# A change to a kernel

A Trainium2 kernel in raw Bass. Each change is traced through the code before it is run; then its result is given, and at the end why.

## The inputs

From the reference program:

~~~python
kernel_name = 'mk_vit_tower_postln_d1_tok_img768_r4_7d75a7'
~~~

The reference program's inputs, by name, type and shape:

~~~text
x: float32 [64, 3, 224, 224]
L0_tok_cls_token: float32 [1, 1, 192]
L0_tok_W: float32 [192, 6912]
L0_tok_b: float32 [192]
L0_attn_W_attn: float32 [192, 576]
L0_attn_b_attn: float32 [576]
L0_attn_W_proj: float32 [192, 192]
L0_attn_b_proj: float32 [192]
L0_ffn_ln1_g: float32 [192]
L0_ffn_ln1_b: float32 [192]
L0_ffn_qkv_w: float32 [576, 192]
L0_ffn_proj_w: float32 [192, 192]
L0_ffn_proj_b: float32 [192]
L0_ffn_ln2_g: float32 [192]
L0_ffn_ln2_b: float32 [192]
L0_ffn_gate_w: float32 [8, 192]
L0_ffn_gate_b: float32 [8]
L0_ffn_w1: float32 [8, 768, 192]
L0_ffn_b1: float32 [8, 768]
L0_ffn_w2: float32 [8, 192, 768]
L0_ffn_b2: float32 [8, 192]
~~~

## The kernel

This version passes the check below. Parts that the changes do not touch are left out, as marked.

~~~python
from contextlib import ExitStack
import numpy as np
import concourse.bass as bass
from concourse import mybir
F32 = mybir.dt.float32
I32 = mybir.dt.int32
ALU = mybir.AluOpType
ACT = mybir.ActivationFunctionType
AX_X = mybir.AxisListType.X
P = 128
BATCH, CHANNELS, SIDE = 64, 3, 224
IMGS = BATCH * CHANNELS
HALF = SIDE // 2
CROP = 192
FREQ = CROP // 2 + 1
PAIR = 2 * FREQ
BINS = 16
BIN = CROP * CROP // BINS
CHUNKS = BIN // 2 // P
DIM = 192
SEQ = BINS + 1
# ... lines 22 to 27 left out
TOKENS = BATCH * SEQ
HEADS, HEAD = 12, 16
KH = DIM // 2
HPH = HEADS // 2
# ... lines 32 to 35 left out
LANE = P // LANES
HS = HPH * SEQ
SCALE = HEAD ** -0.5
EXPERTS, HIDDEN, TOPK = 8, 768, 2
HT = HIDDEN // P
REST = DIM - P
W1_COLS = HIDDEN + HIDDEN // 2 + HT
TT = -(-TOKENS // P)
TPAD = TT * P
TC = 3 * P
NC = TT // 3
MT = TOKENS * TOPK // P + EXPERTS - 1
SHARE_T = TT - 1
TAIL = TOKENS - SHARE_T * P
def constants():
    y = np.arange(HALF)[:, None] + 0.5
    k = np.arange(FREQ)[None, :]
    angle = 2.0 * np.pi * ((2 * y * k) % (2 * SIDE)) / (2 * SIDE)
    dft = np.concatenate([np.cos(angle), np.sin(angle)], 1).astype(np.float32)
    gy, gx = np.meshgrid(np.arange(CROP), np.arange(CROP), indexing="ij")
    dist = np.sqrt((gx - CROP / 2.0) ** 2 + (gy - CROP / 2.0) ** 2).reshape(-1)
    order = np.argsort(dist, kind="stable")
    ky, kx = (gy - CROP // 2).reshape(-1)[order], (gx - CROP // 2).reshape(-1)[order]
    rec = (np.abs(kx) * FREQ + np.abs(ky)).reshape(BINS, BIN)
    sign = (ky * kx < 0).astype(np.int64).reshape(BINS, BIN)
    axis = ((ky == 0) | (kx == 0)).reshape(BINS, BIN)
    first = np.append(2 * np.arange(BIN // 2 - 1) + 1, 0)
    second = np.append(2 * np.arange(BIN // 2 - 1) + 2, BIN - 1)
    fits = (rec[:, first] == rec[:, second]) & ((sign[:, first] != sign[:, second]) | axis[:, first])
    pairs = np.argsort(~fits.all(0), kind="stable")
# ... lines 66 to 70 left out
    index[patch_bin, patch_pair] = RECORDS + np.arange(len(patch_bin))
    swap = np.where(fits, sign[:, first], 0)
    by_step = lambda a: a.reshape(BINS // 2, 2, CHUNKS, P).transpose(3, 0, 2, 1).reshape(P, 2 * BINS // 2 * CHUNKS)
    patch_index = np.zeros((2, PATCHES * P), np.int64)
    patch_swap = np.zeros((2, PATCHES * P), np.int64)
    for n, at in enumerate((first, second)):
        patch_index[n, :len(patch_bin)] = rec[patch_bin, at[patch_pair]]
        patch_swap[n, :len(patch_bin)] = sign[patch_bin, at[patch_pair]]
    by_patch = lambda a: a.reshape(2, PATCHES, P).transpose(2, 1, 0).reshape(P, 2 * PATCHES)
    rank_row = np.concatenate([by_step(index), by_patch(patch_index)], 1).astype(np.int32)
    swap = np.concatenate([by_step(swap), by_patch(patch_swap)], 1)
    swaps = np.stack([swap, 1 - swap], 1).astype(np.float32)
    rank = np.stack([first, second]).reshape(2, CHUNKS, P)
    pos = np.arange(SEQ)[:, None].astype(np.float32)
    div = np.exp(np.arange(0, DIM, 2).astype(np.float32) * (-np.log(10000.0) / DIM))
# ... lines 86 to 88 left out
    lane, key = np.arange(P) % LANE, np.arange(SEQ)
    causal = np.where((lane[:, None] >= key[None, :]) | (lane[:, None] >= SEQ), 0.0, -1e30).astype(np.float32)
    spread = (lane[:, None] == np.arange(HS)[None, :] % SEQ).astype(np.float32)
    own_v = (np.arange(HS)[:, None] // SEQ == np.arange(DIM)[None, :] // HEAD % HPH).astype(np.float32)
    n = np.arange(P)
    e = np.arange(EXPERTS)
    return {"dft": dft, "rank_row": np.ascontiguousarray(rank_row), "swaps": swaps, "rank": rank, "causal": causal, "spread": spread, "own_v": own_v, "identity": np.eye(P, dtype=np.float32),
            "ring_pos": pe[1:].reshape(BINS // 2, 2, 1, DIM).repeat(BATCH, 2).transpose(1, 2, 0, 3).reshape(
                P, BINS // 2, DIM),
# ... lines 98 to 103 stand in the diff
def at_least(eng, sem, n):
    if not (isinstance(n, int) and n <= 0):
        eng.wait_ge(sem, n)
def pipeline(eng, step, first, loops, end):
# ... lines 108 to 117 left out
GROUPS = IMGS // G_IMGS
# ... lines 119 to 125 left out
PIECES = 8
PIECE = FREQ // PIECES
STORES = 16 * (PIECES + 2)
Y_RING, FOLD_RING, A_RING, UV_RING, SS_RING = 4, 2, 4, 2, 2
# ... lines 130 to 133 left out
def spectrum(nc, ctx, sem, xh, table, dft_in, power, w_tok, wt, wt_in, load_constants):
    sb = lambda name, shape, dt=F32: ctx.enter_context(nc.sbuf_tensor(name, shape, dt))
    R = power[0:FREQ].rearrange("p u (k s b) -> p u k s b", s=2, b=BATCH)
    img = sb("img", [HALF, Y_RING, 2, G_IMGS * SIDE])
    fold = sb("fold", [HALF, FOLD_RING, 2, G_IMGS * SIDE])
    dft = sb("dft", [HALF, PAIR])
# ... lines 140 to 144 left out
    ps1 = ctx.enter_context(nc.psum_tensor("ps1", [P, 2, 2, 512], F32))
    ps2 = ctx.enter_context(nc.psum_tensor("ps2", [P, 2, 2, 512], F32))
# ... lines 147 to 161 left out
    def program_sync(sp):
        sp.dma_start(dft[:, :], dft_in).then_inc(dft_in_s, 16)
        sp.sem_inc(root_room, R_GROUPS)
        def load(g, j):
            at_least(sp, fold_done, g - Y_RING + 1)
            at_least(sp, odd_fold, g - Y_RING + 1)
            sp.dma_start(img[:, j % Y_RING, :, :].rearrange("p h n -> p h n"),
                         xh[:, :, bass.ds(g * G_IMGS * SIDE, G_IMGS * SIDE)].rearrange("h p n -> p h n")
                         ).then_inc(img_in[j % Y_RING], 16)
# ... lines 171 to 180 left out
        at = Y_RING
        for p in range(PASSES - 1):
# ... lines 183 to 187 left out
            at = min(first + PIECES, GROUPS)
# ... lines 189 to 292 left out
    def program_vector(dve):
# ... lines 294 to 305 left out
        def combine(u, j):
# ... lines 307 to 311 left out
            for part, op in ((0, ALU.subtract), (1, ALU.add)):
# ... lines 313 to 325 left out
def tokens_of_rings(nc, ctx, sem, rank_row, swaps, index_in, a, table, raw, wt, wt_in, x_all, spare, W, xT, spectrum_done):
    ps = W["psum"]
    sb = lambda name, shape, dt=F32: ctx.enter_context(nc.sbuf_tensor(name, shape, dt))
    RING, SCALED, SWAPPED = 6, 3, 3
# ... lines 330 to 335 left out
    tok = x_all[:, 0:BINS // 2, :]
    batchT = sb("batchT", [KH + 1, 2, 2, P])
    in_x = x_all.rearrange("p t e -> p (t e)")
# ... lines 339 to 342 left out
    ring_pos = W["z"].rearrange("p t e -> p (t e)")[:, 0:BINS // 2 * DIM].rearrange("p (q e) -> p q e", e=DIM)
    b_tok = sb("b_tok", [P, DIM])
    cls = sb("cls", [BATCH, DIM])
    cls_pos = sb("cls_pos", [BATCH, DIM])
    gathered = [sem(f"gathered{i}") for i in range(RING)]
# ... lines 348 to 356 left out
    PAIRS = BINS // 2
    STEPS = PAIRS * CHUNKS
    PATCH_AT = 2
    def by_pairs(eng, step):
        def pair(q, jq):
# ... lines 362 to 368 stand in the diff
                         (cls[:, :], a["cls"].to_broadcast([BATCH, DIM])),
                         (cls_pos[:, :], a["cls_pos"].to_broadcast([BATCH, DIM]))):
            sp.dma_start(dst, src).then_inc(adds_in, 16)
        for t in range(PATCHES):
# ... lines 373 to 375 left out
        ones = a["all_ones"].rearrange("(h p) n -> h (p n)", h=2)[:, 0:xT.shape[2]]
        sp.dma_start(xT[KH:KH + 1], ones[None, :, :]).then_inc(W["pads_set"], 16)
        sp.wait_ge(cls_set, 2)
        sp.dma_start(raw.rearrange("(b s) e -> b s e", s=SEQ)[:, 0, :], cls[:, :]).then_inc(cls_stored, 16)
    def store_tokens(sp):
        sp.wait_ge(tok_out, PAIRS)
# ... lines 382 to 384 left out
    def program_pool(pool):
        pool.wait_ge(index_in, 32)
        spectrum_done(pool)
        def patch_ends():
            for t in range(PATCHES):
                for e in range(2):
                    pool.indirect_dma_start(
                        out=ends(t)[:, e, :], out_offset=None, in_=table[0:RECORDS, :],
                        in_offset=bass.IndirectOffsetOnAxis(
                            ap=rank_row[:, 2 * STEPS + 2 * t + e, None], axis=0)).then_inc(ends_in[t], 16)
        def step(n, j):
# ... lines 396 to 401 left out
            for half in range(2):
                pool.indirect_dma_start(
                    out=rows[:, j % RING, half, :], out_offset=None,
                    in_=table[0:RECORDS if j < PLAIN else ROWS, :],
                    in_offset=bass.IndirectOffsetOnAxis(ap=rank_row[:, 2 * j + half, None], axis=0)
                ).then_inc(gathered[j % RING], 16)
        for n in range(STEPS):
            step(n, n)
    def by_position(buf, first, count):
        return buf[0:KH, :, 0:TOKENS].rearrange("p h (b s) -> p h s b", s=SEQ)[:, :, bass.ds(first, count), :]
    def lanes_at(first, count):
        return xT[0:KH].rearrange("p h (b s) -> p h s b", s=LANE)[:, :, bass.ds(first, count), :]
    def program_tensor(pe):
        pe.wait_ge(wt_in, 16 * CHANNELS)
        def turn(b, j):
# ... lines 417 to 424 left out
            for h in range(2):
                last = pe.transpose(ps[0:KH, 2, h * P:h * P + rows_of], source[:, h * KH:(h + 1) * KH],
                                    W["identity"][0:rows_of, 0:rows_of])
            last.then_inc(turned, 1)
        def project(b, j):
            pe.wait_ge(batch_set, b + 1)
            at_least(pe, q_out, b)
            at_least(pe, k_out, 2 * b)
            n = BATCH if isinstance(b, int) and b == 0 else P
            for t in range(4):
                for h in range(2):
                    last = pe.matmul(ps[0:KH, 3 + t // 2, t % 2 * P:t % 2 * P + n], W["wqk"][0:KH + h, h, t * KH:(t + 1) * KH],
                                     batchT[0:KH + h, j % 2, h, 0:n], start=(h == 0), stop=(h == 1))
            last.then_inc(batch_mm, 1)
        def step(n, j, pair):
            q, chunk = j // CHUNKS, j % CHUNKS
            if q == 0 and chunk == CLS_TURN_AT:
# ... lines 442 to 449 stand in the diff
            for c in range(CHANNELS):
                for s in range(2):
                    last = pe.matmul(ps[:, q % 2, 0:DIM],
                                     points[:, j % SWAPPED, c, s].rearrange("p h b -> p (h b)"), wt[:, c, s, chunk, :],
                                     start=(chunk == 0 and c == 0 and s == 0),
                                     stop=(chunk == CHUNKS - 1 and c == CHANNELS - 1 and s == 1))
# ... lines 456 to 462 stand in the diff
        def batch_copies(b, j):
            if isinstance(b, int) and b == 0:
                act.wait_ge(W["in"], W["in_n"])
            cls_batch = isinstance(b, int) and b == 0
            first, count = (0, 1) if cls_batch else (2 * b - 1, 2)
            n = count * BATCH
            act.wait_ge(turned, b + 1)
            part = ps[0:KH, 2, 0:2 * P].rearrange("p (h n) -> p h n", h=2)[:, :, 0:n]
            act.activation(lanes_at(first, count), part.rearrange("p h (s b) -> p h s b", b=BATCH), ACT.Copy)
            at_least(act, batch_mm, b)
            act.activation(batchT[0:KH, j % 2, :, 0:n], part, ACT.Copy).then_inc(batch_set, 1)
        def batch_q(b, j):
            cls_batch = isinstance(b, int) and b == 0
            first, count = (0, 1) if cls_batch else (2 * b - 1, 2)
            n = count * BATCH
            act.wait_ge(batch_mm, b + 1)
            part = ps[0:KH, 3, 0:2 * P].rearrange("p (h n) -> p h n", h=2)[:, :, 0:n]
            act.activation(by_position(q_all, first, count), part.rearrange("p h (s b) -> p h s b", b=BATCH), ACT.Copy
                           ).then_inc(q_out, 1)
        def scale_ends(t):
            act.wait_ge(ends_in[t], 32)
            at_least(act, patch_done, 2 * (t - 1))
            for e in range(2):
                act.activation(ends_scaled[:, t % 2, e, :].rearrange("p (c b) -> p c b", c=CHANNELS),
                               ends(t)[:, e, :].rearrange("p (c s b) -> p c s b", c=CHANNELS, s=2)[:, :, 1, :],
                               ACT.Identity, scale=swaps[:, 0, 2 * STEPS + 2 * t + e, None]).then_inc(ends_scaled_done, 1)
        def step(n, j, pair):
# ... lines 490 to 492 left out
            act.wait_ge(gathered[j % RING], n // RING * 32 + 32)
            at_least(act, points_done, n - SCALED + 1)
            for half in range(2):
                last = act.activation(scaled[:, j % SCALED, half, :].rearrange("p (c s b) -> p c s b", c=CHANNELS, s=2),
                                      rows[:, j % RING, half, :].rearrange("p (c s b) -> p c s b", c=CHANNELS, s=2
                                                                           )[:, :, ::-1, :], ACT.Identity,
# ... lines 499 to 512 stand in the diff
        dve.memset(batchT[KH:KH + 1, :, 1, :], 1.0).then_inc(cls_set, 1)
        dve.wait_ge(index_in, 32)
        dve.wait_ge(W["in"], W["in_n"])
        dve.wait_ge(adds_in, 64)
        dve.tensor_tensor(cls[:, :], cls[:, :], cls_pos[:, :], ALU.add).then_inc(cls_set, 1)
        dve.tensor_tensor(ring_pos[:, :, :], ring_pos[:, :, :], b_tok[:, None, :].to_broadcast([P, BINS // 2, DIM]),
                          ALU.add).then_inc(adds_set, 1)
        dve.wait_ge(adds_set, 1)
        def finish(q, j):
            dve.wait_ge(points_used, (q + 1) * CHUNKS)
            dve.tensor_tensor(tok[:, bass.ds(q, 1), :], ps[:, j % 2, None, 0:DIM], ring_pos[:, bass.ds(q, 1), :], ALU.add
                              ).then_inc(tok_out, 1)
        def batch_k(b, h):
            cls_batch = isinstance(b, int) and b == 0
            first, count = (0, 1) if cls_batch else (2 * b - 1, 2)
            n = count * BATCH
            dve.wait_ge(batch_mm, b + 1)
            part = ps[0:KH, 4, h * P:h * P + n].rearrange("p (s b) -> p s b", b=BATCH)
            dve.tensor_tensor(by_position(k_own[:, h], first, count),
                              part[:, None, :, :].to_broadcast([KH, HPH, count, BATCH]),
                              W["own"][:, :, None, None].to_broadcast([KH, HPH, count, BATCH]), ALU.mult).then_inc(k_out, 1)
        def join_ends(t):
            at_least(dve, patch_stored[t % 2], t // 2 * 16)
            for e in range(2):
                dve.wait_ge(ends_scaled_done, 2 * t + e + 1)
                dve.scalar_tensor_tensor(
                    out=patch[:, t % 2, :, e, :],
                    in0=ends(t)[:, e, :].rearrange("p (c s b) -> p c s b", c=CHANNELS, s=2)[:, :, 0, :],
                    scalar=swaps[:, 1, 2 * STEPS + 2 * t + e, None],
                    in1=ends_scaled[:, t % 2, e, :].rearrange("p (c b) -> p c b", c=CHANNELS),
                    op0=ALU.mult, op1=ALU.add).then_inc(patch_done, 1)
        def step(n, j, pair):
# ... lines 545 to 549 left out
            for half in range(2):
                kept = rows[:, j % RING, half, :].rearrange("p (d b) -> p d b", b=BATCH)
                other = scaled[:, j % SCALED, half, :].rearrange("p (d b) -> p d b", b=BATCH)
                last = dve.scalar_tensor_tensor(out=points[:, j % SWAPPED].rearrange("p c s h b -> p (c s) h b")[:, :, half, :],
                                                in0=kept, scalar=swaps[:, 1, bass.ds(2 * n + half, 1)], in1=other,
                                                op0=ALU.mult, op1=ALU.add)
            last.then_inc(points_done, 1)
            q, chunk = j // CHUNKS, j % CHUNKS
# ... lines 558 to 570 stand in the diff
        eng.wait_ge(turned, PAIRS + 1)
    return program_sync, program_pool, program_tensor, program_scalar, program_vector, done, store_tokens
class Chain:
    def __init__(self, eng, sem, per):
        self.eng, self.sem, self.per = eng, sem, per
# ... lines 576 to 584 left out
def attention_buffers(sb, space):
    sizes = [AUNITS // 2 * UI * DIM, 2 * 2 * DIM, 4 * 2 * HEADS * SEQ, 2 * LANES * P, 2 * 2 * DIM]
    at = [sum(sizes[:n]) for n in range(6)]
    v_half = lambda buf: buf.rearrange("p (u r g e) -> p u r g e", u=AUNITS // 2, g=2, r=LANES)
    return {
        "v_own": [v_half(space[0:HS, at[0]:at[1]]), v_half(sb("v_own", [HS, sizes[0]])[:])],
        "v": space[:, at[1]:at[2]].rearrange("p (r n) -> p r n", r=2),
        "s": space[:, at[2]:at[3]].rearrange("p (r h t) -> p r h t", r=4, t=SEQ),
        "pT": space[0:HS, at[3]:at[4]].rearrange("p (r n) -> p r n", r=2),
        "o": space[:, at[4]:at[5]].rearrange("p (r h d) -> p r h d", r=2, d=HEAD),
# ... lines 595 to 601 left out
def inverse_root(pool, W, var, sem, done_before):
    pool.tensor_scalar(var, var, EPS, None, ALU.add).then_inc(sem, 1)
    pool.wait_ge(sem, done_before + 1)
    pool.tensor_tensor(var, var, W["minus_half"][:, :, None].to_broadcast([P, var.shape[1], 1]), ALU.pow
# ... lines 606 to 614 left out
def normalise(dve, c, x, mv, out, powed, sem):
    dve.wait_ge(powed, 2 * (c + 1))
    for t in range(c * 3, c * 3 + 3):
        last = dve.tensor_scalar(out[:, t, :], x[:, t, :], mv[:, t, 0:1], mv[:, t, 1:2], ALU.subtract, ALU.mult)
    last.then_inc(sem, 1)
def attention(sem, name, W, B, layer, raw, x_all, ready):
    S = lambda n: sem(f"{name}_{n}")
# ... lines 622 to 643 left out
    def lane_parts(c):
        at, end = c * TC, min((c + 1) * TC, TOKENS)
# ... lines 646 to 652 left out
    def qk_complete(eng):
        if L1:
            eng.wait_ge(q_act, NC * 2)
            eng.wait_ge(k_dve, NC * 2)
# ... lines 657 to 673 left out
    def program_sync(sp):
        if not L1:
            ready(sp)
            for c in range(NC):
                full = min((c + 1) * 3, TOKENS // P)
                sp.dma_start(x_all[:, c * 3:full, :],
                             raw[c * TC:full * P, :].rearrange("(t p) e -> p t e", p=P)).then_inc(raw_in[c], 16)
            sp.dma_start(x_all[0:TAIL, TT - 1, :], raw[SHARE_T * P:TOKENS, :]).then_inc(raw_in[NC - 1], 16)
        else:
            sp.wait_ge(sc_mm, G)
            for e in range(EXPERTS):
                sp.dma_start(W["w1_buf"][:, e], W["w1"][:, e]).then_inc(W["w1_in"], 16)
    def program_pool(pool):
        pool.wait_ge(W["in"], W["in_n"])
        pool.wait_ge(W["fills_set"], 2)
        for c in range(NC if L1 else NC + 1):
# ... lines 690 to 695 left out
            if L1:
                pool.wait_ge(z_done, 3 * (c + 1))
                part = slice(c * 3, c * 3 + 3)
                pool.tensor_tensor(x_all[:, part, :], z[:, part, :], x_all[:, part, :], ALU.add).then_inc(twice, 1)
    def program_tensor(pe):
# ... lines 701 to 721 left out
        def project_v(u):
            if L1:
                pe.wait_ge(xT_done, 2 * min(NC, -(-(u + 1) * UT // TC)))
# ... lines 725 to 760 left out
        def values(u):
# ... lines 762 to 764 left out
            for g in range(2):
                for h in range(2):
                    for r in range(LANES):
                        at = (g * 2 + h) * P + r * LANE
# ... lines 769 to 780 left out
        def out_projection(t):
            if t == 0:
                pe.wait_ge(W["pads_set"], 17)
# ... lines 784 to 812 left out
        else:
            pe.wait_ge(W["pads_set"], 17)
# ... lines 815 to 875 left out
    def program_vector(dve):
        dve.wait_ge(W["in"], W["in_n"])
        def place_k(c):
            first, last_img = images_of(c)
            n = (last_img - first) * SEQ
            for h in range(2):
                dve.wait_ge(qk_mm, c * 4 + 3 + h)
                dve.tensor_tensor(k_own[:, h, :, first * SEQ:last_img * SEQ],
                                  psum[0:KH, QK_BANK[2 + h], None, 0:n].to_broadcast([KH, HPH, n]),
                                  W["own"][:, :, None].to_broadcast([KH, HPH, n]), ALU.mult).then_inc(k_dve, 1)
# ... lines 886 to 888 left out
        marks = 1 if L1 else 2
        def mask_and_max(u):
# ... lines 891 to 893 left out
            if not L1:
                dve.tensor_tensor(s[:, u % 4], scores, W["causal"][:, None, :].to_broadcast([P, 2 * HEADS, SEQ]), ALU.add
                                  ).then_inc(maxed, 1)
                dve.wait_ge(maxed, marks * u + 1)
                scores = s[:, u % 4]
            dve.tensor_reduce(mx[:, u, :], scores, AX_X, ALU.max).then_inc(maxed, 1)
            dve.wait_ge(maxed, marks * (u + 1))
            dve.tensor_tensor(s[:, u % 4], scores, mx[:, u, :, None].to_broadcast([P, 2 * HEADS, SEQ]), ALU.subtract
                              ).then_inc(less, 1)
        def sums(u):
            dve.wait_ge(exped, u + 1)
            dve.tensor_reduce(rs[:, u, :], s[:, u % 4], AX_X, ALU.add).then_inc(summed, 1)
            dve.wait_ge(summed, 2 * u + 1)
            dve.reciprocal(rs[:, u, :], rs[:, u, :]).then_inc(summed, 1)
        def share_out(u):
# ... lines 909 to 911 left out
            dve.tensor_tensor(o[:, u % 2], psum[:, VALUE_BANK, 0:2 * DIM].rearrange("p (h d) -> p h d", d=HEAD),
                              rs[:, u, :, None].to_broadcast([P, 2 * HEADS, HEAD]), ALU.mult).then_inc(o_done, 1)
        def place_v(u):
            dve.wait_ge(own_mm, u + 1)
            for r in range(0, LANES, 2):
                last = dve.tensor_tensor(v_own[u // (G // 2)][:, u % (G // 2), r:r + 2],
                                         psum[0:HS, OWN_BANK + r:OWN_BANK + r + 2, 0:2 * DIM].rearrange(
                                             "p r (g e) -> p r g e", g=2),
                                         W["own_v"][:, None, None, :].to_broadcast([HS, 2, 2, DIM]), ALU.mult)
            last.then_inc(v_done, 1)
        by_units([(1, mask_and_max), (2, sums), (1, place_v), (3, share_out)])
        for c in range(NC + 1 if L1 else NC + 2):
            if c < NC:
                if not L1:
                    dve.wait_ge(raw_in[c], 32 if c == NC - 1 else 16)
                for t in range(c * 3, c * 3 + 3):
                    dve.wait_ge(proj, t + 1)
                    dve.tensor_tensor(z[:, t, :], psum[:, OUT_BANK + t % 4, 0:DIM], x_all[:, t, :], ALU.add
# ... lines 930 to 932 left out
            if 1 <= c <= NC:
                normalise(dve, c - 1, z, mv, W["normed"] if L1 else x_all, pow1, normed)
                if not L1:
                    dve.wait_ge(normed, c)
                    statistics(dve, c - 1, x_all, B["st_next"], B["mv_next"], stat0)
            if not L1 and c >= 2:
                normalise(dve, c - 2, x_all, B["mv_next"], W["normed"], pow0, xin_done)
        dve.wait_ge(normed, NC)
    def done(eng):
        eng.wait_ge(normed, NC)
        if L1:
# ... lines 944 to 950 stand in the diff
    w2 = W["w2_buf"]
    rowin = sb("rowin", [P, 4, 2 * P])
    rowT = sb("rowT", [P, 2, 2, P])
# ... lines 954 to 956 left out
    back = W["back"]
# ... lines 958 to 960 left out
    topf = sb("topf", [P, TT, TOPK])
    e21 = sb("e21", [P, TT])
    den = sb("den", [P, TT])
    share = sb("share", [P, TT, TOPK])
    pick = sb("pick", [P, TOPK, TT, EXPERTS])
    cw = sb("cw", [P, TT, EXPERTS])
    cwT = sb("cwT", [EXPERTS, TPAD])
    both = sb("both", [P, TT + 1, EXPERTS])
    count = sb("count", [P, EXPERTS])
    over = sb("over", [P, EXPERTS, TT])
    tiles = sb("tiles", [P, EXPERTS])
    upto = sb("upto", [P, EXPERTS, EXPERTS])
    end = sb("end", [P, EXPERTS])
    start = sb("start", [P, EXPERTS])
    place = sb("place", [P, TT, EXPERTS])
# ... lines 976 to 981 stand in the diff
    st = sb("st", [P, TT, 6])
    mv = sb("mv", [P, TT, 2])
    psum = W["psum"]
    w2_in, route_mm, route, e_done, counted, slot_done = (
        S("w2_in"), S("route_mm"), S("route"), S("e_done"), S("counted"), S("slot"))
# ... lines 987 to 994 stand in the diff
    U = 4
    ROUTE_MARKS = 16
    HALVES = 2
    def tile_rows(t):
        return P if t < SHARE_T else TAIL
    def by_tiles(eng, parts):
        lags = max(lag for lag, _ in parts)
        def step(n, j):
            for lag, f in parts:
                if not isinstance(n, int) or lag <= n < MT + lag:
                    f(n - lag, (j - lag) % U)
        first = 2 * U
        pipeline(eng, step, first, [(first, MT, U)], MT + lags)
    def expert_of(i, engine):
        return nc.values_load(tile_expert[0:1, bass.ds(i, 1)], engines=[engine], min_val=0, max_val=EXPERTS - 1,
                              skip_runtime_bounds_check_because="the table is clamped to the last expert")
    def program_sync(sp):
        attention_done(sp)
# ... lines 1013 to 1027 stand in the diff
            full = min((c + 1) * 3, SHARE_T)
            sp.dma_start(flat[c * TC:full * P, :].rearrange("(t p) e -> p t e", p=P), normed[:, c * 3:full, :]
                         ).then_inc(out_done, 16)
        sp.dma_start(flat[SHARE_T * P:TOKENS, :], normed[0:TAIL, SHARE_T, :]).then_inc(out_done, 16)
        sp.wait_ge(out_done, 16 * (NC + 1))
    def program_pool(pool):
        pool.wait_ge(W["xs_set"], 16)
        pool.wait_ge(slot_done, 1)
        for t in range(TT):
            for k in range(TOPK):
# ... lines 1038 to 1052 stand in the diff
    def program_tensor(pe):
        attention_done(pe)
        pe.wait_ge(W["in"], W["in_n"])
        pe.wait_ge(counted, 1)
        pe.matmul(psum[:, 1, 0:(TT + 1) * EXPERTS], W["before"], both[:, :, :].rearrange("p t e -> p (t e)"),
                  start=True, stop=False)
        for ahead in range(TT):
            later = TT - ahead
            last = pe.matmul(psum[:, 1, (ahead + 1) * EXPERTS:(TT + 1) * EXPERTS].rearrange("p (t e) -> p t e", t=later),
                             W["all_ones"], both[:, ahead, None, :].to_broadcast([P, later, EXPERTS]),
# ... lines 1063 to 1065 left out
        for t in range(TT):
            last = pe.transpose(psum[0:EXPERTS, 3 + t // 4, t % 4 * P:(t % 4 + 1) * P], cw[:, t, :], W["identity"])
# ... lines 1068 to 1077 left out
        pe.wait_ge(rows_set, 1)
        def row_transposes(i, j):
            pe.wait_ge(row_in[j], i // 4 * 32 + 32)
            at_least(pe, rowT_done, 2 * i)
            pe.transpose(psum[:, 0, 0:P], rowin[:, j, 0:P], W["identity"])
            last = pe.transpose(psum[:, 0, P:2 * P], rowin[:, j, P:2 * P], W["identity"])
# ... lines 1084 to 1098 left out
        def results(i, j):
            e = expert_of(i, mybir.EngineType.PE)
            pe.wait_ge(g_done, 2 * (i + 1))
            at_least(pe, y_done, i - 1)
            for m in range(HT):
                last = pe.matmul(psum[:, 6 + j % 2, 0:DIM], hT[:, j % 2, m * P:(m + 1) * P],
                                 w2[:, bass.ds(e, 1), m, :].rearrange("p a n -> p (a n)"),
# ... lines 1106 to 1131 left out
    def program_vector(dve):
        attention_done(dve)
        dve.wait_ge(W["in"], W["in_n"])
        dve.memset(back[:, SHARE_T], 0.0).then_inc(rows_set, 1)
        c = Chain(dve, route, ROUTE_MARKS)
        c.begin(0)
        dve.wait_ge(W["logits_mm"], NC)
# ... lines 1139 to 1150 left out
        c.did(dve.tensor_copy(topf[:, :, :], topi[:, :, 0:TOPK]))
        c.wait()
        for k in range(TOPK):
            last = dve.tensor_tensor(pick[:, k], W["iota"][:, None, 0:EXPERTS].to_broadcast([P, TT, EXPERTS]),
                                     topf[:, :, k, None].to_broadcast([P, TT, EXPERTS]), ALU.is_equal)
        c.did(last)
        c.wait()
        c.did(dve.tensor_tensor(both[:, 0:TT, :], pick[:, 0], pick[:, 1], ALU.add))
        c.wait()
        dve.memset(both[:, TT, :], 0.0)
        dve.memset(both[TAIL:P, SHARE_T, :], 0.0).then_inc(counted, 1)
        dve.wait_ge(e_done, 1)
        c.did(dve.tensor_scalar(den[:, :], e21[:, :], 1.0, None, ALU.add))
# ... lines 1164 to 1166 left out
        c.did(dve.tensor_tensor(share[:, :, 1], e21[:, :], share[:, :, 0], ALU.mult))
# ... lines 1168 to 1170 left out
        c.did(dve.tensor_tensor(over[:, :, :], count[:, :, None].to_broadcast([P, EXPERTS, TT]),
                                W["multiples"][:, None, :].to_broadcast([P, EXPERTS, TT]), ALU.is_gt))
        c.wait()
        c.did(dve.tensor_reduce(tiles[:, :], over[:, :, :], AX_X, ALU.add))
        c.wait()
        c.did(dve.tensor_tensor(upto[:, :, :], tiles[:, None, :].to_broadcast([P, EXPERTS, EXPERTS]), W["not_past"],
                                ALU.mult))
        c.wait()
        c.did(dve.tensor_reduce(end[:, :], upto[:, :, :], AX_X, ALU.add))
        c.wait()
        dve.tensor_tensor(start[:, :], end[:, :], tiles[:, :], ALU.subtract).then_inc(sh, 1)
        dve.tensor_tensor(past[:, :, :], end[0:1, None, :].to_broadcast([1, MT, EXPERTS]),
                          W["iota"][0:1, 0:MT, None].to_broadcast([1, MT, EXPERTS]), ALU.is_le).then_inc(sh, 1)
        dve.wait_ge(sh, 2)
        dve.tensor_reduce(tile_f[:, :], past[:, :, :], AX_X, ALU.add).then_inc(sh, 1)
        dve.scalar_tensor_tensor(out=place[:, :, :], in0=start[:, None, :].to_broadcast([P, TT, EXPERTS]),
                                 scalar=float(P), in1=psum[:, 1, 0:TT * EXPERTS].rearrange("p (t e) -> p t e", t=TT),
                                 op0=ALU.mult, op1=ALU.add).then_inc(sh, 1)
        dve.wait_ge(sh, 4)
        dve.tensor_scalar(tile_f[:, :], tile_f[:, :], float(EXPERTS - 1), None, ALU.min).then_inc(sh, 1)
        for k in range(TOPK):
            dve.tensor_tensor(picked[:, k], pick[:, k], place[:, :, :], ALU.mult).then_inc(sh, 1)
        dve.wait_ge(sh, 5 + TOPK)
        dve.tensor_reduce(slot_f[:, :, :], picked[:, :, :, :], AX_X, ALU.add).then_inc(sh, 1)
        dve.wait_ge(sh, 6 + TOPK)
        c.did(dve.tensor_copy(slot[:, :, :], slot_f[:, :, :]))
        c.wait()
# ... lines 1198 to 1203 stand in the diff
        dve.wait_ge(sh, 6 + 2 * TOPK)
        dve.tensor_tensor(cw[:, :, :], picked[:, 0], picked[:, 1], ALU.add).then_inc(cw_set, 1)
        for t in range(TT):
            dve.wait_ge(b2_mm, t + 1)
            dve.tensor_tensor(x_all[:, t, :], psum[:, 6 + t % 2, 0:DIM], x_all[:, t, :], ALU.add).then_inc(biased, 1)
        dve.wait_ge(slot_done, 2)
        dve.wait_ge(W["w1_in"], 16 * EXPERTS)
        def place_w1(i, j):
            e = expert_of(i, mybir.EngineType.DVE)
            at_least(dve, g_done, 2 * (i - 1))
# ... lines 1214 to 1226 stand in the diff
                        dve.wait_ge(summed, t * TOPK + k + 1)
                statistics(dve, c, x_all, st, mv, stat)
            if c >= 1:
# ... lines 1230 to 1236 stand in the diff
def build(nc, a, out):
    dram = lambda name, rows, cols: nc.dram_tensor(name, (rows, cols), F32, kind="Internal").ap()
# ... lines 1239 to 1245 stand in the diff
        swaps = ctx.enter_context(nc.sbuf_tensor("swaps", list(a["swaps"].shape), F32))
        index_in, wt_in = sem("index_in"), sem("wt_in")
        power = ctx.enter_context(nc.sbuf_tensor("power", [P, R_BUFS, FREQ * 2 * BATCH], F32))
        again = power[:].rearrange("p u n -> p (u n)")
        K_SIZE = HEADS * TOKENS
        W1_SIZE, W2_SIZE = EXPERTS * W1_COLS, EXPERTS * HT * DIM
        WT_SIZE = CHANNELS * 2 * CHUNKS * DIM
        WT_AT = R_BUFS * FREQ * 2 * BATCH - WT_SIZE
        k_own = again[0:KH, 0:K_SIZE].rearrange("p (a h t) -> p a h t", a=2, t=TOKENS)
        wt = again[:, WT_AT:].rearrange("p (c s k e) -> p c s k e", c=CHANNELS, s=2, e=DIM)
        w1_buf = again[:, 0:W1_SIZE].rearrange("p (e n) -> p e n", e=EXPERTS)
# ... lines 1257 to 1265 stand in the diff
            src = a[source or name]
            loads.append((buf[:], src.to_broadcast(shape) if broadcast else src))
            return buf[:]
        shared = {}
        for name, shape in (("identity", [P, P]), ("own", [KH, HPH]), ("before", [P, P]), ("all_ones", [P, P]),
                            ("iota", [P, MT]), ("multiples", [P, TT]), ("not_past", [P, EXPERTS, EXPERTS]),
                            ("causal", [P, SEQ]), ("spread", [P, HS]), ("own_v", [HS, DIM])):
# ... lines 1273 to 1287 left out
        moe = dict(gate_b=constant("gate_b", [P, EXPERTS], broadcast=True), b2=constant("b2", [EXPERTS, DIM]),
                   g2_rows=constant("g2_rows", [P, 2]), be2_rows=constant("be2_rows", [P, 2]))
        def load_constants(sp):
            for dst, src in loads:
                sp.dma_start(dst, src).then_inc(loaded, 16)
        with ExitStack() as first:
            *spec, stored, root_done = spectrum(nc, first, sem, a["x"], table, a["dft"], power, a["w_tok"], wt, wt_in,
                                                load_constants)
        def spectrum_done(eng):
            eng.wait_ge(root_done, GROUPS)
            for s in stored[:-1]:
                eng.wait_ge(s, STORES)
            eng.wait_ge(stored[-1], 32)
# ... lines 1301 to 1306 stand in the diff
        shared.update(psum=psum, minus_half=minus_half[:, :], fills_set=fills_set, pads_set=pads_set,
                      tT=tT_all[0:KH], tT_all=tT_all[:], normed=sb("normed", [P, TT, DIM]),
                      z=sb("z", [P, TT, DIM]), xT=xT, q=q, k_own=k_own, q_out=sem("q_out"), k_out=sem("k_out"), logits_mm=sem("logits_mm"),
                      xin_done=sem("xin_done"), w1=a["w1"], w1_buf=w1_buf, w1_in=w1_in)
# ... lines 1311 to 1317 stand in the diff
        rings_done, store_tokens = rings[-2:]
        with ExitStack() as third:
            bufs = attention_buffers(lambda n, shape: third.enter_context(nc.sbuf_tensor(n, shape, F32)),
# ... lines 1321 to 1327 stand in the diff
            sp.dma_start(rank_row[:, :], a["rank_row"]).then_inc(index_in, 16)
            sp.dma_start(swaps[:, :, :], a["swaps"]).then_inc(index_in, 16)
            spec[0](sp)
            rings[0](sp)
            store_tokens(sp)
            att0[0](sp)
# ... lines 1334 to 1339 stand in the diff
        def _(pool):
            spec[1](pool)
            rings[1](pool)
            att0[1](pool)
            att0[-1](pool)
            att1[1](pool)
            moe_p[1](pool)
        @block.tensor
        def _(pe):
# ... lines 1349 to 1353 left out
            att1[2](pe)
            moe_p[2](pe)
        @block.scalar
        def _(act):
# ... lines 1358 to 1361 left out
            att0[-1](act)
            att1[3](act)
            moe_p[3](act)
        @block.vector
# ... lines 1366 to 1371 stand in the diff
            dve.memset(q[:, :, TOKENS:TPAD], 0.0)
            dve.memset(x_all[TAIL:P, TT - 1, :], 0.0).then_inc(pads_set, 1)
            rings[4](dve)
            att0[4](dve)
            att0[-1](dve)
            att1[4](dve)
            moe_p[4](dve)
def kernel(**inputs):
# ... lines 1380 to 1382 left out
    x = np.roll(i["x"], (BATCH // 2, CHANNELS // 2), axis=(0, 1))
    x = x.transpose(2, 1, 0, 3).reshape(SIDE, IMGS, SIDE)
# ... lines 1385 to 1387 left out
    w_tok = i["L0_tok_W"].T.reshape(CHANNELS, BIN, DIM)[:, const.pop("rank")]
    w1 = i["L0_ffn_w1"].transpose(0, 2, 1)
    by_rows = lambda v: np.stack([v[:P], np.concatenate([v[P:], v[P:]])], 1)
    arrays = dict(
        const,
        x=np.stack([x[:HALF], x[:HALF - 1:-1]]).reshape(2, HALF, IMGS * SIDE),
        cls=i["L0_tok_cls_token"].reshape(1, DIM), w_tok=w_tok.transpose(3, 0, 1, 2, 4), b_tok=i["L0_tok_b"][None],
# ... lines 1395 to 1397 left out
        g1=i["L0_ffn_ln1_g"].reshape(2, KH).T, be1=i["L0_ffn_ln1_b"].reshape(2, KH).T,
        g2=i["L0_ffn_ln2_g"].reshape(2, KH).T, be2=i["L0_ffn_ln2_b"].reshape(2, KH).T,
        gate=i["L0_ffn_gate_w"].T, gate_b=i["L0_ffn_gate_b"][None],
        g2_rows=by_rows(i["L0_ffn_ln2_g"]), be2_rows=by_rows(i["L0_ffn_ln2_b"]),
        w1=np.concatenate([w1[:, :P], w1[:, P:].reshape(EXPERTS, REST, HT // 2, 2, P).transpose(0, 3, 1, 2, 4).reshape(
            EXPERTS, P, HIDDEN // 2), i["L0_ffn_b1"].reshape(EXPERTS, HT, P).transpose(0, 2, 1)], 2).transpose(1, 0, 2),
        w2=i["L0_ffn_w2"].transpose(0, 2, 1).reshape(EXPERTS * HT, P, DIM), b2=i["L0_ffn_b2"])
    nc = _bacc.Bacc("TRN2", target_bir_lowering=False, num_devices=1)
    feed, aps = {}, {}
    for n in INPUTS:
        v = np.ascontiguousarray(arrays[n])
        feed[f"in_{n}"] = v
        aps[n] = nc.dram_tensor(f"in_{n}", v.shape, mybir.dt.from_np(v.dtype), kind="ExternalInput").ap()
    out = nc.dram_tensor("out_0", (BATCH, SEQ, DIM), F32, kind="ExternalOutput").ap()
    build(nc, aps, out)
    return _run(nc, [feed], core_ids=[0]).results[0]["out_0"]
~~~

## The check

Each version is built for the chip and then run in the instruction-level simulator with its race detector on. The run must end, and the outputs must be finite and agree with the reference within bounds. A version can fail by a data race, a semaphore race, a deadlock, NaN or inf, wrong values, a read of memory that it has not written, or a refusal by the build. The simulator fills memory that was never written with NaN and refuses most reads of bytes that still belong to an earlier tile.

## Change 1, to the kernel above

~~~diff
--- before.py
+++ after.py
@@ -98,6 +98,8 @@
             "cls_pos": pe[None, 0],
             "own": (np.arange(KH)[:, None] // HEAD == np.arange(HPH)).astype(np.float32),
             "before": (n[:, None] < n[None, :]).astype(np.float32), "all_ones": np.ones((P, P), np.float32),
+            "row_number": (1 + np.arange(TOPK)[None, :, None] * TPAD + np.arange(TT)[None, None, :] * P
+                           + n[:, None, None]).astype(np.int32),
             "iota": np.tile(np.arange(MT, dtype=np.float32), (P, 1)),
             "multiples": np.tile(P * np.arange(TT, dtype=np.float32), (P, 1)),
             "not_past": np.tile((e[None, :] <= e[:, None]).astype(np.float32), (P, 1, 1))}
@@ -362,7 +364,7 @@
             for chunk in range(CHUNKS):
                 step(q * CHUNKS + chunk, jq * CHUNKS + chunk, q)
         pipeline(eng, pair, 2, [(2, PAIRS, 2)], PAIRS)
-    FINISH_AT, TURN_AT, COPY_AT, PROJECT_AT, K_AT, Q_AT, CLS_TURN_AT = 2, 3, 0, 1, 4, 7, 4
+    FINISH_AT, TURN_AT, COPY_AT, PROJECT_AT, K_AT, Q_AT, CLS_TURN_AT = 2, 3, 5, 6, 7, 8, 3
     def program_sync(sp):
         spectrum_done(sp)
         for dst, src in ((ring_pos[:, :, :], a["ring_pos"]), (b_tok[:, :], a["b_tok"].to_broadcast([P, DIM])),
@@ -442,8 +444,8 @@
                 turn(0, 0)
             if q >= 1 and chunk == TURN_AT:
                 turn(pair, q)
-            if q >= 1 and chunk == PROJECT_AT:
-                project(pair - 1, q - 1)
+            if chunk == PROJECT_AT:
+                project(pair, q)
             if chunk == 0:
                 at_least(pe, tok_out, pair - 1)
             pe.wait_ge(points_done, n + 1)
@@ -456,7 +458,6 @@
             last.then_inc(points_used, 1)
         for n in range(STEPS):
             step(n, n, n // CHUNKS)
-        project(PAIRS - 1, PAIRS - 1)
         turn(PAIRS, PAIRS)
         project(PAIRS, PAIRS)
     def program_scalar(act):
@@ -499,14 +500,12 @@
                                       scale=swaps[:, 0, bass.ds(2 * n + half, 1)])
             last.then_inc(scaled_done, 1)
             q, chunk = j // CHUNKS, j % CHUNKS
-            if q >= 1 and chunk == COPY_AT:
-                batch_copies(pair - 1, q - 1)
-            if q >= 1 and chunk == Q_AT:
-                batch_q(pair - 1, q - 1)
+            if chunk == COPY_AT:
+                batch_copies(pair, q)
+            if chunk == Q_AT:
+                batch_q(pair, q)
         act.wait_ge(index_in, 32)
         by_pairs(act, step)
-        batch_copies(PAIRS - 1, PAIRS - 1)
-        batch_q(PAIRS - 1, PAIRS - 1)
         batch_copies(PAIRS, PAIRS)
         batch_q(PAIRS, PAIRS)
     def program_vector(dve):
@@ -558,13 +557,12 @@
             if q >= 1 and chunk == FINISH_AT:
                 finish(pair - 1, q - 1)
             for h in range(2):
-                if q >= 1 and chunk == K_AT + h:
-                    batch_k(pair - 1, h)
+                if chunk == K_AT + h:
+                    batch_k(pair, h)
         by_pairs(dve, step)
         finish(PAIRS - 1, PAIRS - 1)
-        for b in (PAIRS - 1, PAIRS):
-            for h in range(2):
-                batch_k(b, h)
+        for h in range(2):
+            batch_k(PAIRS, h)
     def done(eng):
         eng.wait_ge(cls_stored, 16)
         eng.wait_ge(tok_stored, 32)
@@ -944,7 +942,7 @@
             eng.wait_ge(tT_done, 2 * NC)
             eng.wait_ge(twice, NC)
     return program_sync, program_pool, program_tensor, program_scalar, program_vector, done
-def experts(nc, ctx, sem, W, x_all, xs, ys, out, attention_done):
+def experts(nc, ctx, sem, W, x_all, xs, marks, results, out, attention_done):
     sb = lambda n, shape, dt=F32: ctx.enter_context(nc.sbuf_tensor(f"moe_{n}", shape, dt))
     S = lambda n: sem(f"moe_{n}")
     w1, normed = W["w1_buf"], W["normed"]
@@ -976,6 +974,9 @@
     picked = sb("picked", [P, TOPK, TT, EXPERTS])
     slot_f = sb("slot_f", [P, TOPK, TT])
     slot = sb("slot", [P, TOPK, TT], I32)
+    in_tiles, mark_f = [sb(n, [P, TOPK, TT]) for n in ("in_tiles", "mark_f")]
+    reached = sb("reached", [P, TOPK, TT, MT])
+    mark_at = sb("mark_at", [P, TOPK, TT], I32)
     past = sb("past", [1, MT, EXPERTS])
     tile_f = sb("tile_f", [1, MT])
     tile_expert = sb("tile_expert", [1, MT], I32)
@@ -987,8 +988,11 @@
     sent, row_in, x_tr, rowT_done, w1_set, h_mm, g_done, y_mm, y_done = (
         S("sent"), [S(f"row_in{i}") for i in range(4)], S("x_tr"), S("rowT"), S("w1_set"), S("h_mm"), S("g_done"),
         S("y_mm"), S("y"))
-    y_stored = [S(f"y_stored{i}") for i in range(4)]
-    gathered = [S(f"gathered{t}") for t in range(TT)]
+    mark = sb("mark", [P, TOPK, TT], I32)
+    mark_now = sb("mark_now", [P, MT], I32)
+    y_sent = [S(f"y_sent{i}") for i in range(4)]
+    marked, mark_set, mark_in, placed = S("marked"), S("mark_set"), S("mark_in"), S("placed")
+    back_in = [S(f"back_in{c}") for c in range(NC)]
     cw_set, cw_tr, cwT_done, b2_mm, biased = S("cw_set"), S("cw_tr"), S("cwT"), S("b2_mm"), S("biased")
     rows_set, summed, stat, powed, final, out_done = (
         S("rows_set"), S("summed"), S("stat"), S("pow"), S("final"), S("out"))
@@ -1013,15 +1017,28 @@
         for e in range(0, EXPERTS, 2):
             sp.dma_start(w2[:, e:e + 2], W["w2"][e * HT:(e + 2) * HT].rearrange("(e m) p n -> p e m n", m=HT)
                          ).then_inc(w2_in, 16)
+        sp.dma_start(mark[:, :, :], W["row_number"]).then_inc(mark_set, 16)
         sp.wait_ge(sent, 16 * TOPK * TT)
         def load(i, j):
             at_least(sp, x_tr, i - 3)
             sp.dma_start(rowin[:, j, 0:DIM], xs[bass.ds(i * P, P), :]).then_inc(row_in[j], 16)
             sp.dma_start(rowin[:, j, DIM:2 * P], xs[bass.ds(i * P, P), P:DIM]).then_inc(row_in[j], 16)
-        def store(i, j):
-            sp.wait_ge(y_done, i + 1)
-            sp.dma_start(ys[bass.ds(i * P, P), :], y[:, j, :]).then_inc(y_stored[j], 16)
-        by_tiles(sp, [(0, load), (3, store)])
+        for i in range(8):
+            load(i, i % 4)
+        sp.wait_ge(marked, 16 * TOPK * TT)
+        sp.dma_start(mark_now[:, :], marks.rearrange("(p i) c -> p (i c)", p=P)).then_inc(mark_in, 16)
+        for i in range(8, MT):
+            load(i, i % 4)
+        for j in range(4):
+            sp.wait_ge(y_sent[j], 16 * (MT // 4))
+        for c in range(NC):
+            full = min((c + 1) * 3, SHARE_T)
+            for k in range(TOPK):
+                at = 1 + k * TPAD
+                sp.dma_start(back[:, c * 3:full, k, :],
+                             results[at + c * TC:at + full * P, :].rearrange("(t p) e -> p t e", p=P)).then_inc(back_in[c], 16)
+                if c == NC - 1:
+                    sp.dma_start(back[0:TAIL, SHARE_T, k, :], results[at + SHARE_T * P:at + TOKENS, :]).then_inc(back_in[c], 16)
         flat = out.rearrange("b s e -> (b s) e")
         for c in range(NC):
             sp.wait_ge(final, c + 1)
@@ -1038,15 +1055,19 @@
                 n = tile_rows(t)
                 pool.indirect_dma_start(out=xs, out_offset=bass.IndirectOffsetOnAxis(ap=slot[0:n, k, t, None], axis=0),
                                         in_=normed[0:n, t, :], in_offset=None).then_inc(sent, 16)
-        for j in range(4):
-            pool.wait_ge(y_stored[j], 16 * (MT // 4))
-        pool.wait_ge(rows_set, 1)
+        pool.wait_ge(W["marks_clear"], 16)
+        pool.wait_ge(mark_set, 16)
+        pool.wait_ge(placed, 6)
         for t in range(TT):
             for k in range(TOPK):
                 n = tile_rows(t)
-                pool.indirect_dma_start(out=back[0:n, t, k, :], out_offset=None, in_=ys,
-                                        in_offset=bass.IndirectOffsetOnAxis(ap=slot[0:n, k, t, None], axis=0)
-                                        ).then_inc(gathered[t], 16)
+                pool.indirect_dma_start(out=marks, out_offset=bass.IndirectOffsetOnAxis(ap=mark_at[0:n, k, t, None], axis=0),
+                                        in_=mark[0:n, k, t, None], in_offset=None).then_inc(marked, 16)
+        pool.wait_ge(mark_in, 16)
+        for i in range(MT):
+            pool.wait_ge(y_done, i + 1)
+            pool.indirect_dma_start(out=results, out_offset=bass.IndirectOffsetOnAxis(
+                ap=mark_now[:, i, None], axis=0), in_=y[:, i % 4, :], in_offset=None).then_inc(y_sent[i % 4], 16)
         for c in range(NC):
             pool.wait_ge(stat, 2 * (c + 1))
             inverse_root(pool, W, mv[:, c * 3:c * 3 + 3, 1:2], powed, 2 * c)
@@ -1198,6 +1219,18 @@
         dve.sem_inc(slot_done, 1)
         dve.tensor_copy(tile_expert[:, :], tile_f[:, :]).then_inc(slot_done, 1)
         c.end()
+        dve.tensor_scalar(in_tiles[:, :, :], slot_f[:, :, :], 1.0 / P, None, ALU.mult).then_inc(placed, 1)
+        dve.tensor_scalar(mark_f[:, :, :], slot_f[:, :, :], float(MT), float(MT * P - 1), ALU.mult, ALU.add).then_inc(placed, 1)
+        dve.wait_ge(placed, 2)
+        dve.tensor_tensor(reached[:, :, :, :], W["iota"][:, None, None, :].to_broadcast([P, TOPK, TT, MT]),
+                          in_tiles[:, :, :, None].to_broadcast([P, TOPK, TT, MT]), ALU.is_le).then_inc(placed, 1)
+        dve.wait_ge(placed, 3)
+        dve.tensor_reduce(in_tiles[:, :, :], reached[:, :, :, :], AX_X, ALU.add).then_inc(placed, 1)
+        dve.wait_ge(placed, 4)
+        dve.scalar_tensor_tensor(out=mark_f[:, :, :], in0=in_tiles[:, :, :], scalar=-float(MT * P - 1), in1=mark_f[:, :, :],
+                                 op0=ALU.mult, op1=ALU.add).then_inc(placed, 1)
+        dve.wait_ge(placed, 5)
+        dve.tensor_copy(mark_at[:, :, :], mark_f[:, :, :]).then_inc(placed, 1)
         for k in range(TOPK):
             dve.tensor_tensor(picked[:, k], pick[:, k], share[:, :, k, None].to_broadcast([P, TT, EXPERTS]),
                               ALU.mult).then_inc(sh, 1)
@@ -1214,13 +1247,13 @@
             dve.tensor_copy(w1_now[:, j % 2, None, :], w1[:, bass.ds(e, 1), :]).then_inc(w1_set, 1)
         def copy_y(i, j):
             dve.wait_ge(y_mm, i + 1)
-            at_least(dve, y_stored[j], i // 4 * 16)
+            at_least(dve, y_sent[j], i // 4 * 16)
             dve.tensor_copy(y[:, j, :], psum[:, 6 + j % 2, 0:DIM]).then_inc(y_done, 1)
         by_tiles(dve, [(0, place_w1), (2, copy_y)])
         for c in range(NC + 1):
             if c < NC:
+                dve.wait_ge(back_in[c], 16 * TOPK * (2 if c == NC - 1 else 1))
                 for t in range(c * 3, c * 3 + 3):
-                    dve.wait_ge(gathered[t], 16 * TOPK)
                     for k in range(TOPK):
                         dve.scalar_tensor_tensor(out=x_all[:, t, :], in0=back[:, t, k, :], scalar=share[:, t, k:k + 1],
                                                  in1=x_all[:, t, :], op0=ALU.mult, op1=ALU.add).then_inc(summed, 1)
@@ -1230,7 +1263,7 @@
                 normalise(dve, c - 1, x_all, mv, normed, powed, final)
     sh = S("sh")
     return program_sync, program_pool, program_tensor, program_scalar, program_vector
-INPUTS = ["dft", "rank_row", "swaps", "ring_pos", "cls_pos", "causal", "spread", "own_v", "identity", "own", "before", "all_ones", "iota",
+INPUTS = ["dft", "rank_row", "swaps", "ring_pos", "cls_pos", "causal", "spread", "own_v", "identity", "own", "before", "all_ones", "iota", "row_number",
           "multiples", "not_past", "x", "cls", "w_tok", "b_tok",
           "wqk0", "wv0", "bqk0", "bv0", "wp0", "bp0", "wqk1", "wv1", "wp1", "bp1",
           "g1", "be1", "g2", "be2", "gate", "gate_b", "w1", "w2", "b2", "g2_rows", "be2_rows"]
@@ -1239,7 +1272,8 @@
     table = dram("power_table", ROWS, RECORD)
     raw = dram("ring_tokens", TOKENS, DIM)
     xs = dram("expert_inputs", MT * P, DIM)
-    ys = dram("expert_outputs", MT * P, DIM)
+    marks = nc.dram_tensor("expert_marks", (MT * P, 1), I32, kind="Internal").ap()
+    results = dram("expert_results", 1 + TOPK * TPAD, DIM)
     with ExitStack() as ctx:
         sem = lambda name: ctx.enter_context(nc.semaphore(name))
         rank_row = ctx.enter_context(nc.sbuf_tensor("rank_row", list(a["rank_row"].shape), I32))
@@ -1257,9 +1291,9 @@
         w2_buf = again[:, K_SIZE:K_SIZE + W2_SIZE].rearrange("p (e m n) -> p e m n", e=EXPERTS, m=HT)
         back = again[:, W1_SIZE:W1_SIZE + TT * TOPK * DIM].rearrange("p (t k e) -> p t k e", t=TT, k=TOPK)
         sb = lambda n, shape, dt=F32: ctx.enter_context(nc.sbuf_tensor(n, shape, dt))
-        fills_set, pads_set, loaded, xs_set, w1_in = (
+        fills_set, pads_set, loaded, xs_set, w1_in, marks_clear = (
             sem("fills_set"), sem("pads_set"), sem("loaded"), sem("xs_set"),
-            sem("w1_in"))
+            sem("w1_in"), sem("marks_clear"))
         loads = []
         def constant(name, shape, *, source=None, broadcast=False):
             buf = sb(f"c_{name}", shape)
@@ -1301,6 +1335,7 @@
         psum = ctx.enter_context(nc.psum_tensor("psum", [P, 8, 512], F32))
         minus_half = sb("minus_half", [P, 1])
         zeros = sb("zeros", [P, DIM])
+        no_rows = sb("no_rows", [P, MT], I32)
         x_all = sb("x_all", [P, TT, DIM])
         tT_all = sb("tT", [P, 2, TPAD])
         xT, q = sb("xT", [KH + 1, 2, BATCH * LANE]), sb("q", [KH, 2, TPAD])
@@ -1311,7 +1346,7 @@
         shared["in"], shared["in_n"] = loaded, 16 * len(loads)
         for w in layers + [moe]:
             w.update(shared)
-        moe.update(w2=a["w2"], w2_buf=w2_buf, back=back, xs_set=xs_set)
+        moe.update(w2=a["w2"], w2_buf=w2_buf, back=back, xs_set=xs_set, marks_clear=marks_clear, row_number=a["row_number"])
         with ExitStack() as second:
             rings = tokens_of_rings(nc, second, sem, rank_row, swaps, index_in, a, table, raw, wt, wt_in, x_all, again[:, K_SIZE:WT_AT], layers[0], xT,
                                     spectrum_done)
@@ -1321,7 +1356,7 @@
                                      again[:, K_SIZE:])
         att0 = attention(sem, "a0", layers[0], bufs, 0, raw, x_all, rings_done)
         att1 = attention(sem, "a1", layers[1], bufs, 1, raw, x_all, att0[-1])
-        moe_p = experts(nc, ctx, sem, moe, x_all, xs, ys, out, att1[-1])
+        moe_p = experts(nc, ctx, sem, moe, x_all, xs, marks, results, out, att1[-1])
         block = ctx.enter_context(nc.Block())
         @block.sync
         def _(sp):
@@ -1334,6 +1369,7 @@
             sp.wait_ge(fills_set, 1)
             sp.dma_start(xs.rearrange("(t p) e -> p t e", p=P), zeros[:, None, :].to_broadcast([P, MT, DIM])
                          ).then_inc(xs_set, 16)
+            sp.dma_start(marks.rearrange("(p i) c -> p (i c)", p=P), no_rows[:, :]).then_inc(marks_clear, 16)
             att1[0](sp)
             moe_p[0](sp)
         @block.gpsimd
@@ -1366,6 +1402,7 @@
         def _(dve):
             spec[4](dve)
             spectrum_done(dve)
+            dve.memset(no_rows[:, :], 0)
             dve.memset(zeros[:, :], 0.0).then_inc(fills_set, 1)
             dve.memset(minus_half[:, :], -0.5).then_inc(fills_set, 1)
             dve.memset(xT[0:KH].rearrange("p h (b s) -> p h b s", s=LANE)[:, :, :, SEQ:LANE], 0.0)
~~~

### Trace

1. The hunks in order.
- `row_number`: int32 input [128,2,9], values 1+k·1152+t·128+p.
- Token stage: offsets become COPY 5, PROJECT 6, K 7 and 8, Q 8, CLS_TURN 3. `project`, `batch_copies` and `batch_q` now take `(pair, q)`, and `batch_k` takes `(pair, h)`. Touches PSUM banks 2 to 4, `batchT`, `turned`, `batch_set`, `batch_mm`, `q_out`, `k_out`.
- Tails: the PAIRS-1 batch leaves the PE, ACT and DVE tails.
- `experts`: parameters `marks` and `results` replace `ys`; six SBUF tensors added; `y_sent`, `marked`, `mark_set`, `mark_in`, `placed`, `back_in` replace `y_stored` and `gathered`.
- SP: static loads, `mark_now` load, `back` loads. Pool: mark scatters, then one scatter of `y` per tile. DVE: mark address arithmetic, new waits.
- `build`: DRAM `marks` and `results`, `no_rows`, `marks_clear`, the clearing DMA and its memset.

2. Constants: TOKENS = 1088, TT = 9, TPAD = 1152, NC = 3, MT = 17+7 = 24, TAIL = 64, CHUNKS = 2304/256 = 9. All chunk offsets lie in 0..8, so K_AT+1 = 8 and Q_AT = 8 do occur.

3. Does the earlier batch cycle? Pair 0: PE `turn(0, 0)` at chunk 3 raises `turned` to 1. ACT at the end of its chunk 5 waits `turned` 1, copies, and sets `batch_set` 1. PE at the start of chunk 6 waits `batch_set` 1 and gives `batch_mm` 1. DVE at chunks 7 and 8 waits that and gives `k_out` 2; ACT at chunk 8 gives `q_out` 1. Before blocking, ACT has already scaled chunk 5, so PE's `points_done` for chunk 5 is not held up. No cycle.

4. Pair 1: DVE `finish(0)` at chunk 2 needs `points_used` 9, already issued; PE turn 1 follows at chunk 3; `project(1)` needs `batch_set` 2, `q_out` 1, `k_out` 2, all from steps already passed. Pair 7 gives batch 7; the tails do turn 8, project 8, copies 8, Q 8, K 8 after `finish(7)`. Totals stay 9 for `q_out` and 18 for `k_out`, which `attention` expects.

5. Are the banks guarded? Banks 3 and 4 are rewritten by `project(b)` only after `at_least(pe, q_out, b)` and `at_least(pe, k_out, 2 * b)`. `batchT` slot j%2 is rewritten after `at_least(act, batch_mm, b)`. The waits in `turn` are left out, but its order relative to the preceding copy becomes looser, not tighter: copy b-1 now sits a pair earlier than turn b. In the looped form `pair` is a register and `q` a static index; the loop starts at pair 2, and the old `q >= 1` code required loop j to keep parity with the pair. Batch 0 is met with an integer 0, so `cls_batch` holds. Closed.

6. Is the mark address right? A slot s = 128i+p must sit at 24p+i for the load `"(p i) c -> p (i c)"`. The code forms 24s+3071, counts iota values ≤ s/128, which is i+1, and subtracts 3071(i+1): 24s−3071i = 24p+i. For s = 3071, i = 23: 73704−70633 = 3071. The values stay far below 2^24, and division by 128 is exact. The `placed` waits 2, 3, 4, 5 come between each write and its reader; Pool waits 6. `slot_f` was awaited at `sh` 6+TOPK before.

7. Operands: `reached` is [128,2,9,24], a tensor with three free dims as `by_position` already gives. All DVE inputs are SBUF from partition 0. Known SBUF growth is about 2.2 KB per partition; the total cannot be formed. Semaphores fall by one (13 removed, 12 added).

8. First reads. `no_rows` is memset directly before `zeros` on DVE; SP waits `fills_set` 1 before both DMAs. The Trainium skill states the VectorE queue is strict FIFO, so the later memset's increment follows. `marks` is cleared before the scatters (`marks_clear` 16), and `mark` is loaded (`mark_set` 16). SP reads `marks` after `marked` reaches 16·18 = 288, the full total; Pool waits `mark_in` 16 before using `mark_now`.

9. Does the wait for marks deadlock? SP issues loads 0..7; load 7 needs `x_tr` 4, which does not depend on sends. Pool's mark scatters need `placed`, the clear, `mark_set` and the slots. DVE blocks first at `copy_y(4)` on `y_sent[0]` 16, which scatter 0 supplies once `mark_in` arrives. Scatter i waits `y_done` i+1; each slot has six sends, and SP waits 96 on each. Each slot has one send in flight, so no shared count is ambiguous.

10. `results`: 2305 rows; the greatest index is 1+1152+1087 = 2240. SP reads rows 1..1088 and 1153..2240, each written by exactly one marked slot, after all four `y_sent` totals. `back_in` gets 32, 32 and 64, matching `16 * TOPK * (2 if ...)`.

11. Pool lost `wait_ge(rows_set, 1)`, and SP writes `back[0:64, 8]` after the memset of that area. PE keeps `pe.wait_ge(rows_set, 1)` before the row transposes, so every `y_mm`, `y_done` and `y_sent` follows the memset. Region `again[9264:12720]` remains clear of `w1_buf` (ends 9264) and `w2_buf` (starts 13056). Closed.

12. What of unfilled slots? 3072−2176 = 896 have mark 0, so several scatters write `results` row 0, repeatedly within a DMA and between DMAs i and i+1, which only the four-slot ring bounds. The Trainium skill says a repeated index keeps one writer's data, and that DMAs on one queue are not ordered. Row 0 is never read, since every read starts at `at = 1 + k * TPAD`, so no value depends on the winner. Whether the detector reports write against write on that row is not shown: unordered scatters to `xs` already run, but to distinct rows. This stays a possible race with no effect on data.

13. Values and liveness hold on every traced path. The riskiest access is the scatter to row 0 of `results`; its data consequence is closed by the reads starting at row 1, though a strict detector could object. Forecast: a pass is more likely, with a data race as the chief alternative.

Verdict before the run: it passes the check (chance of passing: 66 in 100).

### Result

The version failed with a data race.

~~~text
RaceCondition: Single-core race (core 0)
WRITE(expert_results) without proper synchronization with prior op WRITE(expert_results) that updates moe_y_sent3 to 32, but this WRITE only waited on moe_y_sent3 >= 16. Both are SDMA packets (numbered per (queue, engine) ring, over the whole run, in the order their producers registered them): prior is packets on SWDGE queue 0 (qPoolDynamic) engines 8,9,10,11,12,13,14,15 (#195 on engine 0); current is packets on SWDGE queue 0 (qPoolDynamic) engines 8,9,10,11,12,13,14,15 (#198 on engine 0): the two DMAs spray these bytes over their engines differently (or the simulator does not know which engin [cut]
Prior Instruction I-1441 :  PL DMACopy out=[dt.float32@expert_results_set:[[192, 2305], [1, 192]]] in=[dt.float32@moe_y_set+576:[[768, 128], [1, 192]], dt.int32@moe_mark_now_set+7:[[24, 128], [1, 1]], R[Pool_last_index_1439]] queue=qPoolDynamic mode=Copy oob_is_err=True cce_op=AluOpType.bypass single_packet=False ant_dge_precooked=False  update:S[moe_y_sent3]+=16
Current Instruction I-1453 :  PL DMACopy out=[dt.float32@expert_results_set:[[192, 2305], [1, 192]]] in=[dt.float32@moe_y_set+384:[[768, 128], [1, 192]], dt.int32@moe_mark_now_set+10:[[24, 128], [1, 1]], R[Pool_last_index_1451]] queue=qPoolDynamic mode=Copy oob_is_err=True cce_op=AluOpType.bypass single_packet=False ant_dge_precooked=False  update:S[moe_y_sent2]+=16
~~~

## Trying a fix

Step 12 names it: `expert_results` row 0. The prior write is tile 7 (`moe_mark_now_set+7`, raising `moe_y_sent3` to 32); the current is tile 10, ordered only behind 16. The message is cut at the engines. Zeros from `no_rows` cause it; each slot needs its own row.

~~~diff
--- before.py
+++ after.py
@@ -101,4 +101,5 @@
             "row_number": (1 + np.arange(TOPK)[None, :, None] * TPAD + np.arange(TT)[None, None, :] * P
                            + n[:, None, None]).astype(np.int32),
+            "spare_rows": (1 + TOPK * TPAD + n[:, None] * MT + np.arange(MT)[None, :]).astype(np.int32),
             "iota": np.tile(np.arange(MT, dtype=np.float32), (P, 1)),
             "multiples": np.tile(P * np.arange(TT, dtype=np.float32), (P, 1)),
@@ -1056,5 +1057,5 @@
                 pool.indirect_dma_start(out=xs, out_offset=bass.IndirectOffsetOnAxis(ap=slot[0:n, k, t, None], axis=0),
                                         in_=normed[0:n, t, :], in_offset=None).then_inc(sent, 16)
-        pool.wait_ge(W["marks_clear"], 16)
+        pool.wait_ge(W["marks_clear"], 32)
         pool.wait_ge(mark_set, 16)
         pool.wait_ge(placed, 6)
@@ -1264,5 +1265,5 @@
     sh = S("sh")
     return program_sync, program_pool, program_tensor, program_scalar, program_vector
-INPUTS = ["dft", "rank_row", "swaps", "ring_pos", "cls_pos", "causal", "spread", "own_v", "identity", "own", "before", "all_ones", "iota", "row_number",
+INPUTS = ["dft", "rank_row", "swaps", "ring_pos", "cls_pos", "causal", "spread", "own_v", "identity", "own", "before", "all_ones", "iota", "row_number", "spare_rows",
           "multiples", "not_past", "x", "cls", "w_tok", "b_tok",
           "wqk0", "wv0", "bqk0", "bv0", "wp0", "bp0", "wqk1", "wv1", "wp1", "bp1",
@@ -1274,5 +1275,5 @@
     xs = dram("expert_inputs", MT * P, DIM)
     marks = nc.dram_tensor("expert_marks", (MT * P, 1), I32, kind="Internal").ap()
-    results = dram("expert_results", 1 + TOPK * TPAD, DIM)
+    results = dram("expert_results", 1 + TOPK * TPAD + MT * P, DIM)
     with ExitStack() as ctx:
         sem = lambda name: ctx.enter_context(nc.semaphore(name))
@@ -1370,4 +1371,6 @@
             sp.dma_start(xs.rearrange("(t p) e -> p t e", p=P), zeros[:, None, :].to_broadcast([P, MT, DIM])
                          ).then_inc(xs_set, 16)
+            sp.dma_start(no_rows[:, :], a["spare_rows"]).then_inc(marks_clear, 16)
+            sp.wait_ge(marks_clear, 16)
             sp.dma_start(marks.rearrange("(p i) c -> p (i c)", p=P), no_rows[:, :]).then_inc(marks_clear, 16)
             att1[0](sp)
@@ -1403,5 +1406,4 @@
             spec[4](dve)
             spectrum_done(dve)
-            dve.memset(no_rows[:, :], 0)
             dve.memset(zeros[:, :], 0.0).then_inc(fills_set, 1)
             dve.memset(minus_half[:, :], -0.5).then_inc(fills_set, 1)
~~~

Unfilled slots now keep 2305+24p+i, at most 5376 in 5377 rows, while filled slots keep rows 1 to 2240, so no two writes of `results` meet, inside one scatter or between two. `marks_clear` reaches 32, which Pool awaits, and SP waits 16 between load and store. SBUF and semaphore totals stay the same. The remaining risk is a fault in the `back` loads or the final sums, which the stopped run may not have reached. Chance of passing: 85 in 100.

The patched version passed the check.

The run bears out the cause: with a distinct row for each slot, the race report is gone. It is a cure rather than added order; scatters within three tiles of each other stay unordered but their writes no longer meet. The price is 3072 more rows of `results`, an added load of `spare_rows` and one SP wait. Row 0 is now unused. The hunks passed together, so none is proven alone, and the patched version was not run on a chip.

## Why change 1 failed

The deciding rule, from the message and the Trainium skill's page "DMA: Bandwidth & Descriptors", is that one queue does not order the writes of two DMAs; a wait on the first one's completion semaphore does. The kernel before the change needed no such order here, because it stored the tiles to distinct rows of `ys`.

A chip would likely return the same output from the failing version (not run): reads start at row 1, and row 0 is never read. The skill page says a repeated index keeps one writer's data.

The trace in hindsight. Step 12 reached the place but left it as only a possible race because the row is never read, and step 13 still held a pass to be more likely. The check counts a data race itself as failure, whatever the bytes are used for, so "no effect on data" closed nothing.

The printed numbers also made the overlap certain. The 896 empty slots leave at least seven of the 24 tiles with some empties. Seven tiles spaced four apart would span 25, so two lie within three of each other, where the ring orders nothing.

The patched version leaves these counts as the trace gives them, and they hold on recount: 13 semaphores removed and 12 added, `marked` 288, 96 per `y_sent`, highest row read 2240, regions ending at 9264 and 12720.

To carry over. When a scatter sends unused lanes to one dummy row, either order the scatters that can write it, for example by waits on completion semaphores (no wait can go between two writes of one scatter, so this does nothing for a row repeated within one), or give the unused lanes distinct rows, as the patch does; the race detector objects to two scatters' unordered writes even if nobody reads that row.
